# A change to a kernel

A Trainium2 kernel in raw Bass. Each change is traced through the code before it is run; then its result is given, and at the end why.

## The inputs

From the reference program:

~~~python
kernel_name = 'mk_cond_seq_d2_seqx_r8_b1f871'
~~~

The reference program's inputs, by name, type and shape:

~~~text
x: float32 [2, 512, 128]
cond_1024: float32 [2, 128]
L0_cond_norm1_w: float32 [128]
L0_cond_film1_w: float32 [128, 256]
L0_cond_film1_b: float32 [256]
L0_cond_q_w: float32 [128, 128]
L0_cond_q_b: float32 [128]
L0_cond_k_w: float32 [128, 128]
L0_cond_k_b: float32 [128]
L0_cond_v_w: float32 [128, 128]
L0_cond_v_b: float32 [128]
L0_cond_proj_w: float32 [128, 128]
L0_cond_proj_b: float32 [128]
L0_cond_norm2_w: float32 [128]
L0_cond_film2_w: float32 [128, 256]
L0_cond_film2_b: float32 [256]
L0_cond_mlp_w1: float32 [128, 512]
L0_cond_mlp_b1: float32 [512]
L0_cond_mlp_w2: float32 [512, 128]
L0_cond_mlp_b2: float32 [128]
L1_cond_W_ada: float32 [128, 128]
L1_cond_b_ada: float32 [128]
L1_cond_ln1_g: float32 [128]
L1_cond_ln1_b: float32 [128]
L1_cond_Wqkv: float32 [3072, 128]
L1_cond_qn_g: float32 [64]
L1_cond_qn_b: float32 [64]
L1_cond_kn_g: float32 [64]
L1_cond_kn_b: float32 [64]
L1_cond_Wout: float32 [128, 1024]
L1_cond_mlp_g: float32 [128]
L1_cond_mlp_b: float32 [128]
L1_cond_Wgate: float32 [8, 128]
L1_cond_fc1s: float32 [8, 512, 128]
L1_cond_b1s: float32 [8, 512]
L1_cond_fc2s: float32 [8, 128, 512]
L1_cond_b2s: float32 [8, 128]
~~~

## The kernel

This version passes the check below. Parts that the changes do not touch are left out, as marked.

~~~python
from contextlib import ExitStack
import concourse.bass as bass
from concourse import mybir
P = 128
F32 = mybir.dt.float32
F32R = mybir.dt.float32r
BF16 = mybir.dt.bfloat16
I32 = mybir.dt.int32
ALU = mybir.AluOpType
ACT = mybir.ActivationFunctionType
AX = mybir.AxisListType.X
BYTES = {F32: 4, F32R: 4, BF16: 2, I32: 4}
# ... lines 13 to 19 left out
def wait(eng, semaphore, value):
    if isinstance(value, int) and value <= 0:
# ... lines 22 to 25 left out
def film_attention_then_expert_choice(
# ... lines 27 to 30 left out
    B, N, D = x.shape
    TOK = B * N
    TC = TOK // P
    NC = N // P
# ... lines 35 to 41 left out
    CAP = TOK // E
    DC = DD // P
    UNITS = H * B
    PER = 4
    STEPS = UNITS // PER
# ... lines 47 to 49 left out
    CANDS = (1 << DIGIT) - 1
    DIGITS = BITS // DIGIT
    NOWHERE = 255.0
    assert D == P and CAP == P and B == 2 and NC == 4 and HD == 64 and HC == DC == 4 and E == 8
    ctx = ExitStack()
    with ctx:
        class Area:
            def __init__(self, start):
                self.at = start
            def __call__(self, name, shape, dt=F32):
                size = BYTES[dt]
                for n in shape[1:]:
                    size *= n
                t = nc.alloc_sbuf_tensor_at(name, shape, dt, offset=self.at)
                self.at += (size + 31) // 32 * 32
                return t
        def sem(name):
# ... lines 67 to 73 stand in the diff
        ident = keep("ident", [P, P])
        ones_bf = keep("ones_bf", [P, P], BF16)
        before_bf = keep("before_bf", [P, P], BF16)
        iota_row = keep("iota_row", [P, P])
        minus_half = keep("minus_half", [P, TC])
        centring = keep("centring", [P, P])
        minus_ident = keep("minus_ident", [P, P], F32R)
        shift = keep("shift", [P, TC])
        early_rows = keep("early_rows", [EARLY, P])
        late_rows = keep("late_rows", [NROWS - EARLY, P])
        cols = keep("cols", [P, NROWS])
        affine = keep("affine", [P, 3, 2, B])
        silu = keep("silu", [P, 3, B])
        x_att = keep("x_att", [P, TC, D])
        wout_T = keep("wout_T", [P, KC, D])
        wgate_T = keep("wgate_T", [P, E])
        table_call = keep("table_call", [P, 2])
# ... lines 91 to 97 left out
        h_T = early("h_T", [P, TOK])
        h_hi = early("h_hi", [P, TOK], F32R)
        h_lo = early("h_lo", [P, TOK], F32R)
        fc_start = early.at
        sq0 = early("sq0", [P, TC, D])
        xn = early("xn", [P, TC, D])
        mlp_start = early.at
        qT0 = early("qT0", [P, TOK])
        kT0 = early("kT0", [P, TOK])
        v0 = early("v0", [P, TC, D])
        oT0 = early("oT0", [P, TOK])
        u0 = Area(mlp_start)("u0", [P, HC, TOK])
        x_mid = early("x_mid", [P, TC, D])
        p0 = early("p0", [P, 2, N])
# ... lines 112 to 146 left out
        v_s = loop("v_s", [P, PER, NC, D])
        kq32 = loop("kq32", [P, 2, N // 2])
        q_s = loop("q_s", [P, 2, 2, N], F32R)
        k_s = loop("k_s", [P, 2, 2, N], F32R)
        k_low = loop("k_low", [P, 2, 2, N], F32R)
        negmax = loop("negmax", [P, 4])
        probs = loop("probs", [P, 2, N])
# ... lines 154 to 159 left out
        onehot_T = moe("onehot_T", [P, E, TOK], F32R)
# ... lines 161 to 163 left out
        xa_T = moe2("xa_T", [P, TOK])
# ... lines 165 to 169 left out
        sum_T = Area(area_start + 16 * E * D)("sum_T", [P, TOK])
# ... lines 171 to 190 left out
        w_rows = Area(area_start + 20 * E * D)("w_rows", [E, 2, N])
# ... lines 192 to 201 left out
        norm_in, norm_sq, norm_ss, norm_rstd, norm_done, norm_T, h_act, h_dve, h_split = (
            sem(n) for n in ("norm_in", "norm_sq", "norm_ss", "norm_rstd", "norm_done", "norm_T",
                             "h_act", "h_dve", "h_split"))
# ... lines 205 to 213 left out
        qkv_done, sq_done, ss_done, rstd_done, normed, v_taken, v_placed = (
            sem(n) for n in ("qkv_done", "sq_done", "ss_done", "rstd_done", "normed", "v_taken", "v_placed"))
        kqT_done, kq_affine, highs_done, lows_done, q_hi_moved, split_done, o_normed = (
            sem(n) for n in ("kqT_done", "kq_affine", "highs_done", "lows_done", "q_hi_moved", "split_done",
# ... lines 218 to 220 left out
        scores_done, max_done, exp_done, probsT_done, probs_copied, pv_done = (
            sem(n) for n in ("scores_done", "max_done", "exp_done", "probsT_done", "probs_copied", "pv_done"))
        xaT_done, xaT_act, xaT_dve, logits_done, logits_sub, gate_exp, gate_ready = (
            sem(n) for n in ("xaT_done", "xaT_act", "xaT_dve", "logits_done", "logits_sub", "gate_exp",
                             "gate_ready"))
        tn_means, tn_ss, tn_scale, tn_done, tn_high, tn_diff, tn_split = (
            sem(n) for n in ("tn_means", "tn_ss", "tn_scale", "tn_done", "tn_high", "tn_diff", "tn_split"))
        digit_step, cmp_done, count_done = sem("digit_step"), sem("cmp_done"), sem("count_done")
        masks_ready, ranks_done, taken_ready, slots_done, slots_ready, hots_done, gate_split = (
            sem(n) for n in ("masks_ready", "ranks_done", "taken_ready", "slots_done", "slots_ready",
                             "hots_done", "gate_split"))
        fcT_done, fcT_copied = sem("fcT_done"), sem("fcT_copied")
        xg_done, xg_ready, wslot_done, wslot_ready, hotT_done, hotT_copied = (
            sem(n) for n in ("xg_done", "xg_ready", "wslot_done", "wslot_ready", "hotT_done",
                             "hotT_copied"))
        w_rows_done, w_rows_copied = sem("w_rows_done"), sem("w_rows_copied")
        sum_copied, sumT_done = sem("sum_copied"), sem("sumT_done")
# ... lines 238 to 246 stand in the diff
        def kq_from(p):
# ... lines 248 to 262 stand in the diff
                return () if p is None else ((p, p),)
            return ((u + ahead, j + ahead),) if c == chunk else ()
        def attended(b):
            return UNITS - (B - 1 - b) * PER // B
        QK_BANKS, WOUT_BANKS, V_BANKS = 2 * KC // 4, KC // 4, H // 4
        W_BANKS = QK_BANKS + WOUT_BANKS + V_BANKS
        SPLITS = QK_BANKS + V_BANKS
        def weight_bank(n):
            return bank[7] if n < QK_BANKS + WOUT_BANKS else bank[5 + n % 2]
        def weight_part(t, n):
            if n < QK_BANKS:
                kind, h0 = (1, 0)[n * 4 // KC], n * 8 % H
                return t[:, h0:h0 + 8, kind * HD:kind * HD + HD]
            m = n - QK_BANKS - WOUT_BANKS
            h0 = m // 2 * 8
            return t[:, h0:h0 + 8, 2 * HD:2 * HD + D].rearrange("p (k t) d -> p t k d", t=2)[:, m % 2, :, :]
        def weight_psum(n):
# ... lines 280 to 292 left out
        for name, halves in (("kq_g", (kn_g, qn_g)), ("kq_b", (kn_b, qn_b))):
            r = late_at(name)
            for half, v in enumerate(halves):
                late_loads.append((late_rows[r:r + 1, half * HD:half * HD + HD], v.rearrange("(a d) -> a d", a=1)))
        block = ctx.enter_context(nc.Block())
        @block.sync
        def _(sp):
            for dst, src in early_loads:
                sp.dma_start(dst, src).then_inc(early_in, 16)
            sp.dma_start(film1[:, :], film1_w).then_inc(film1_in, 16)
            for t, src in ((wq0, q_w), (wk0, k_w), (wv0, v_w)):
                sp.dma_start(t[:, :], src).then_inc(qkv_in, 16)
            for t, src in ((vb0, v_b), (pb0, proj_b), (mb0, mlp_b2)):
                sp.dma_start(t[:, :], src.rearrange("(a d) -> a d", a=1).to_broadcast([P, D]))\
                  .then_inc(bcast_in, 16)
            sp.dma_start(wada[:, :], W_ada).then_inc(wada_in, 16)
            for dst, src in late_loads:
                sp.dma_start(dst, src).then_inc(late_in, 16)
            sp.dma_start(film2[:, :], film2_w).then_inc(film2_in, 16)
            sp.dma_start(wp0[:, :], proj_w).then_inc(proj_in, 16)
            sp.dma_start(w10[:, :], mlp_w1).then_inc(mlp_in, 16)
            sp.dma_start(w20[:, :, :], mlp_w2.rearrange("(c p) d -> p c d", p=P)).then_inc(mlp_in, 16)
# ... lines 315 to 321 stand in the diff
            sp.dma_start(b2_all[:, :, :], b2s.unsqueeze(0).to_broadcast([P, E, D])).then_inc(fc_in, 16)
            for half in range(2):
                sp.wait_ge(final_ready, half + 1)
                sp.dma_start(out[half].rearrange("(c p) d -> p c d", p=P),
                             final[:, half * NC:half * NC + NC, :]).then_inc(stored, 16)
            sp.wait_ge(stored, 32)
        @block.gpsimd
        def _(pool):
            steps = [0]
            def link(ins):
                steps[0] += 1
                ins.then_inc(pool_step, 1)
                pool.wait_ge(pool_step, steps[0])
            link(pool.memset(ident[:, :], 0.0))
            pool.affine_select(out=ident[:, :], in_=ident[:, :], compare_op=ALU.not_equal, fill=1.0, base=0,
                               pattern=[[-1, P]], channel_multiplier=1).then_inc(consts, 1)
            pool.memset(minus_half[:, :], -0.5).then_inc(consts, 1)
# ... lines 339 to 361 left out
            bias = lambda t: t[:, :].unsqueeze(1).to_broadcast([P, TC, D])
            pool.tensor_tensor(x_in[:, :, :], x_in[:, :, :], bias(pb0), ALU.add).then_inc(xpb_ready, 1)
# ... lines 364 to 371 left out
            def piece_scale(p, lows_before):
                wait(pool, ss_done, p + 1)
                wait(pool, normed, p)
                wait(pool, lows_done, 2 * lows_before)
                pool.tensor_tensor(qk_rstd[:, :, :].rearrange("p c t -> p (c t)"),
                                   qk_ms[:, :, :].rearrange("p c t -> p (c t)"),
                                   minus_half[:, 0:2 * NC], ALU.pow).then_inc(rstd_done, 1)
            def piece_low(p, p_in, scales_before):
                wait(pool, highs_done, p + 1)
                wait(pool, rstd_done, scales_before)
                wait(pool, scores_done, group_unused(p, p_in))
                for lo, dst in ((HD, q_s), (0, k_low)):
                    hi = lo + HD
                    pool.tensor_tensor(piece_at(dst, p_in, lo, hi), kq32[lo:hi, :, :],
                                       piece_at(k_s, p_in, lo, hi).bitcast(F32), ALU.subtract)\
                        .then_inc(lows_done, 1)
            def body(i, last=False):
                for j in range(PER):
                    u = i * PER + j
                    if not (last and j >= PER - 3):
                        piece_scale(u + 3, u + 2)
                    if not (last and j >= PER - 2):
                        piece_low(u + 2, j + 2, UNITS if last else u + 4)
            piece_scale(0, 0)
            piece_scale(1, 0)
            at = slice(NC, TC)
            pool.wait_ge(centre_ready, 1)
            pool.tensor_tensor(xn[:, at, :], x_att[:, at, :], spread(centre[:, at], [P, NC, D]), ALU.add)\
# ... lines 400 to 411 stand in the diff
            pool.wait_ge(tn_ss, TC)
            link(pool.tensor_scalar(meansq[:, :], sumsq[:, :], 1.0 / D, EPS1, ALU.mult, ALU.add))
            link(pool.tensor_tensor(rstd[:, :], meansq[:, :], minus_half[:, :], ALU.pow))
            pool.tensor_tensor(shift[:, :], centre[:, :], rstd[:, :], ALU.mult).then_inc(tn_scale, 1)
        @block.scalar
        def _(act):
            act.dma_start(x_in[:, :, :], x.rearrange("b (c p) d -> p (b c) d", p=P)).then_inc(x_loaded, 16)
            act.dma_start(wqkv_raw[:, :, :], Wqkv.rearrange("(c p) d -> p c d", p=P)).then_inc(wqkv_in, 16)
            act.wait_ge(x_loaded, 16)
            def square(src, b):
                act.activation(sq0[:, b * NC:b * NC + NC, :], src[:, b * NC:b * NC + NC, :], ACT.Square)\
                   .then_inc(norm_sq, 1)
            square(x_in, 0)
            square(x_in, 1)
            act.wait_ge(cols_ready, 1)
            act.activation(silu[:, 0, :], cols[:, 0:B], ACT.Exp, scale=-1.0).then_inc(cond_exp, 1)
            def into_h(k):
                act.wait_ge(norm_T, 2 * k + 1)
                if k < 2:
                    act.wait_ge(affine_ready, k + 1)
                act.activation(h_T[:, 0:N], bank[1][:, :], ACT.Identity, bias=affine[:, k, 1, 0:1],
                               scale=affine[:, k, 0, 0:1]).then_inc(h_act, 1)
            into_h(0)
            for b in range(B):
                act.wait_ge(qkv0_done, 3 * b + 2)
                act.activation(kT0[:, b * N:b * N + N], bank[5 + b][:, :], ACT.Identity, bias=col("k_b"))\
# ... lines 438 to 451 left out
            for g in range(TC):
                act.wait_ge(max0_done, g + 1)
                wait(act, pT0_done, g - 1)
                act.activation(p0[:, g % 2, :], bank[1 + g % 2][:, :], ACT.Exp, bias=soft0[:, g, 0:1],
# ... lines 456 to 471 left out
            def gelu0(n):
                b, c = n // HC, n % HC
                act.wait_ge(u0_done, n + 1)
                act.activation(u0[:, c, b * N:b * N + N], bank[3 + n % 2][:, :], ACT.Gelu,
                               bias=col("mlp_b1", c)).then_inc(gelu0_done, 1)
# ... lines 477 to 483 left out
            square(xn, 0)
            for n in range(HC, 2 * HC):
                gelu0(n)
            act.wait_ge(norm_T, 5)
            for half in range(2):
                act.activation(h_T[:, half * (N // 2):(half + 1) * (N // 2)],
                               bank[1][:, half * (N // 2):(half + 1) * (N // 2)], ACT.Identity,
                               bias=affine[:, 2, 1, 0:1], scale=affine[:, 2, 0, 0:1]).then_inc(h_act, 1)
            act.activation(table_call[:, 0:1], minus_half[:, 0:1], ACT.Exp)
            def piece_in(p, p_in):
                wait(act, qkv_done, p + 1)
                wait(act, sq_summed, p)
                qkv = in_banks(p)
                act.activation(qk_sq[:, :, :, :].rearrange("p c t d -> p c (t d)"), qkv[:, :, 0:2 * HD],
                               ACT.Square).then_inc(sq_done, 1)
                wait(act, v_placed, p - 1)
                act.activation(v_new[:, p_in % 2, :, :], qkv[:, :, 2 * HD:2 * HD + D], ACT.Copy)\
                   .then_inc(v_taken, 1)
# ... lines 502 to 508 left out
            def piece_affine(p):
                wait(act, kqT_done, p + 1)
                if not (isinstance(p, int) and p == 1):
                    wait(act, lows_done, 2 * p)
                act.activation(kq_from(p).rearrange("p h n -> p (h n)"), bank[5][:, :], ACT.Identity,
                               bias=col("kq_b"), scale=col("kq_g")).then_inc(kq_affine, 1)
# ... lines 515 to 523 left out
            def chunk_exp(g, u, c, j):
# ... lines 525 to 528 left out
                act.activation(probs[:, c % 2, :], bank[c % 2][:, :], ACT.Exp, bias=negmax[:, c:c + 1],
                               accum_out=row_sum[:, j % 2, c:c + 1]).then_inc(exp_done, 1)
            def copy_probs(g, c):
                wait(act, probsT_done, g + 1)
                wait(act, pv_done, g - 1)
                act.activation(probs_T[:, c % 2, :, :].rearrange("p c n -> p (c n)"), bank[2 + c % 2][:, :],
                               ACT.Copy).then_inc(probs_copied, 1)
            def body(i, first=False, last=False):
                for j in range(PER):
                    u = i * PER + j
                    start = first and j == 0
                    for c in range(NC):
                        g = u * NC + c
                        if not (last and j >= PER - 3):
                            for p, p_in in due("enter", first, u, j, c, 0, 3):
                                piece_in(p, p_in)
                        if not (last and j >= PER - 2):
                            for p, _ in due("affine", first, u, j, c, 1, 2):
                                piece_affine(p)
# ... lines 548 to 557 stand in the diff
            piece_in(0, 0)
            piece_in(1, 1)
            piece_place(0, 0)
            piece_place(1, 1)
            piece_affine(0)
            q_high(0)
            piece_affine(1)
            act.wait_ge(norm_in, 2)
# ... lines 566 to 572 stand in the diff
            body(STEPS - 1, last=True)
            copy_probs(UNITS * NC - 2, 0)
            copy_probs(UNITS * NC - 1, 1)
            for b in range(B):
                act.wait_ge(o_normed, attended(b))
                for t in range(b * NC, b * NC + NC):
                    act.activation(tn_sq[:, t, :], x_att[:, t, :], ACT.Identity, scale=-1.0 / D,
                                   accum_out=centre[:, t:t + 1]).then_inc(tn_means, 1)
                if b == 0:
                    act.wait_ge(xaT_done, 1)
                    act.activation(xa_T[:, 0:N], bank[6], ACT.Copy).then_inc(xaT_act, 1)
            act.wait_ge(logits_sub, 1)
            act.activation(gate_x[:, :, :], gate_x[:, :, :], ACT.Exp).then_inc(gate_exp, 1)
            act.activation(table_call[:, 1:2], minus_half[:, 0:1], ACT.Gelu_apprx_tanh)
            act.wait_ge(tn_means, TC)
            for t in range(TC):
                act.activation(tn_sq[:, t, :], x_att[:, t, :], ACT.Square, bias=centre[:, t:t + 1],
# ... lines 590 to 597 left out
            for t in range(TC):
                act.activation(tn[:, t, :], x_att[:, t, :], ACT.Identity, bias=shift[:, t:t + 1],
                               scale=rstd[:, t:t + 1]).then_inc(tn_done, 1)
            for half in range(2):
                at = slice(half * NC, half * NC + NC)
                act.wait_ge(tn_done, NC * (half + 1))
# ... lines 604 to 614 left out
            for c in range(TC):
                if c == TC - 1:
                    for q in range(2):
                        act.wait_ge(xg_done, q + 1)
                        act.activation(xg[:, 4 * q:4 * q + 4, :].rearrange("p e n -> p (e n)"),
                                       bank[1 + q][:, :], ACT.Identity, bias=col("mlp_b"),
                                       scale=col("mlp_g")).then_inc(xg_ready, 1)
# ... lines 622 to 626 left out
            for e in range(E):
                act.wait_ge(fc1_done, e + 1)
                wait(act, fc2_done, e - 1)
                for c in range(DC):
                    last = act.activation(ug[:, e % 2, c, :], bank[1 + e % 2][:, c * CAP:c * CAP + CAP],
                                          ACT.Gelu_apprx_tanh, bias=col("b1s", e * DC + c))
                last.then_inc(gelu_done, 1)
            act.wait_ge(sum_done, 1)
            act.activation(sum_T[:, 0:N], bank[7], ACT.Copy).then_inc(sum_copied, 1)
        @block.vector
        def _(dve):
# ... lines 638 to 642 left out
            def sum_squares(k, b):
                dve.wait_ge(norm_sq, 2 * k + b + 1)
                at = slice(b * NC, b * NC + NC)
                dve.tensor_reduce(sumsq[:, at], sq0[:, at, :], AX, ALU.add).then_inc(norm_ss, 1)
            def scaled(k, b, src):
                dve.wait_ge(norm_rstd, 2 * k + b + 1)
                at = slice(b * NC, b * NC + NC)
                dve.tensor_tensor(xn[:, at, :], src[:, at, :], spread(rstd[:, at], [P, NC, D]), ALU.mult)\
                   .then_inc(norm_done, 1)
            def into_h(k):
                dve.wait_ge(norm_T, 2 * k + 2)
                dve.tensor_scalar(h_T[:, N:TOK], bank[2][:, :], affine[:, k, 0, 1:2], affine[:, k, 1, 1:2],
                                  ALU.mult, ALU.add).then_inc(h_dve, 1)
            sum_squares(0, 0)
            sum_squares(0, 1)
# ... lines 658 to 663 left out
            scaled(0, 0, x_in)
            def film_affine(k, film, fb, w):
                link(dve.tensor_scalar(affine[:, k, 0, :], film[:, 0:B], col(fb), 1.0, ALU.add, ALU.add))
                dve.tensor_scalar(affine[:, k, 0, :], affine[:, k, 0, :], col(w), None, ALU.mult)
                link(dve.tensor_scalar(affine[:, k, 1, :], film[:, B:2 * B], col(fb, 1), None, ALU.add))
# ... lines 669 to 671 left out
            scaled(0, 1, x_in)
# ... lines 673 to 678 left out
            def late_affine():
                dve.wait_ge(ada_done, 1)
                film_affine(1, bank[0], "film2_b", "norm2_w")
                for b in range(B):
                    dve.tensor_copy(affine[:, 2, 0, b:b + 1], col("ln1_g"))
                link(dve.tensor_scalar(affine[:, 2, 1, :], bank[0][:, 8:8 + B], col("b_ada"), col("ln1_b"),
# ... lines 685 to 688 left out
            for b in range(B):
                dve.wait_ge(qkv0_done, 3 * b + 1)
                dve.tensor_scalar(qT0[:, b * N:b * N + N], bank[3 + b][:, :], col("q_b"), float(D) ** -0.5,
# ... lines 692 to 696 left out
            def attended0(b):
                dve.wait_ge(o0_done, NC * (b + 1))
                dve.tensor_copy(oT0[:, b * N:b * N + N], bank[5 + b][:, :]).then_inc(o0_copied, 1)
# ... lines 700 to 730 left out
            sum_squares(1, 0)
            attended0(1)
            scaled(1, 0, x_mid)
            batch_out0(1)
            weights_low(QK_BANKS + WOUT_BANKS)
            sum_squares(1, 1)
            weights_low(QK_BANKS + WOUT_BANKS + 1)
            scaled(1, 1, x_mid)
# ... lines 739 to 748 left out
            def split_h(lo, hi):
                at = slice(lo, hi)
                link(dve.tensor_copy(h_hi[:, at], h_T[:, at]))
                dve.tensor_tensor(h_lo[:, at], h_T[:, at], h_hi[:, at].bitcast(F32), ALU.subtract)\
                   .then_inc(h_split, 1)
# ... lines 754 to 756 left out
            dve.tensor_tensor(xn[:, at, :], x_att[:, at, :], spread(centre[:, at], [P, NC, D]), ALU.add)\
               .then_inc(norm_in, 1)
            sum_squares(2, 0)
            scaled(2, 0, xn)
            for half in range(2):
                dve.wait_ge(h_act, 3 + half)
                split_h(half * (N // 2), (half + 1) * (N // 2))
            def piece_ss(p):
                wait(dve, sq_done, p + 1)
                dve.tensor_reduce(qk_ss[:, :, :], qk_sq[:, :, :, :], AX, ALU.add).then_inc(sq_summed, 1)
                wait(dve, sq_summed, p + 1)
                wait(dve, rstd_done, p)
                dve.tensor_scalar(qk_ms[:, :, :], qk_ss[:, :, :], 1.0 / HD, EPS1, ALU.mult, ALU.add)\
                   .then_inc(ss_done, 1)
            def piece_norm(p, p_in):
                wait(dve, rstd_done, p + 1)
                wait(dve, v_taken, p + 1)
                wait(dve, kqT_done, p - 1)
                dve.tensor_tensor(qk_n[:, p_in % 2, :, :, :],
                                  in_banks(p)[:, :, 0:2 * HD].rearrange("p c (t d) -> p c t d", d=HD),
                                  spread(qk_rstd[:, :, :], [P, NC, 2, HD]), ALU.mult).then_inc(normed, 1)
            def piece_high(p, p_in):
                wait(dve, kq_affine, p + 1)
# ... lines 780 to 782 left out
                if isinstance(p, int) and p < 2:
# ... lines 784 to 786 left out
            def piece_low(p, p_in):
                wait(dve, lows_done, 2 * p + 2)
                wait(dve, q_hi_moved, p + 1)
                dve.tensor_copy(piece_at(k_s, p_in, HD, P), piece_at(k_s, p_in, 0, HD).bitcast(F32))\
                   .then_inc(split_done, 1)
            def lows_here(p):
                for lo, dst in ((HD, q_s), (0, k_low)):
                    hi = lo + HD
                    dve.tensor_tensor(piece_at(dst, p, lo, hi), kq_from(p)[lo:hi, :, :],
                                      piece_at(k_s, p, lo, hi).bitcast(F32), ALU.subtract).then_inc(lows_done, 1)
# ... lines 797 to 800 left out
            def unit_out(u, slot, b):
                o = bank[4][:, :].rearrange("p (c d) -> p c d", d=D)
                wait(dve, pv_done, 4 * u + 4)
                dve.reciprocal(o_rec[:, :], row_sum[:, slot, :]).then_inc(o_rec_done, 1)
                wait(dve, o_rec_done, u + 1)
                wait(dve, o_normed, u)
                for c in range(NC):
                    at = x_att[:, b * NC + c, :]
                    last = dve.scalar_tensor_tensor(out=at, in0=o[:, c, :], scalar=o_rec[:, c:c + 1], in1=at,
                                                    op0=ALU.mult, op1=ALU.add)
                last.then_inc(o_normed, 1)
            def body(i, first=False, last=False):
                for j in range(PER):
                    u = i * PER + j
                    start = first and j == 0
                    for c in range(NC):
                        g = u * NC + c
# ... lines 818 to 830 stand in the diff
                        if not (last and j >= PER - 3):
                            for p, _ in due("total", first, u, j, c, 0, 3):
                                piece_ss(p)
# ... lines 834 to 843 stand in the diff
            dve.wait_ge(ss_done, 1)
            piece_ss(1)
            piece_norm(0, 0)
            block_out(1)
            dve.tensor_scalar(centre[:, NC:TC], centre[:, NC:TC], 1.0 / D, None, ALU.mult).then_inc(centre_ready, 1)
# ... lines 849 to 857 stand in the diff
            body(STEPS - 1, last=True)
            unit_out(UNITS - 1, 1, B - 1)
            dve.wait_ge(o_normed, UNITS)
            for c in range(CANDS):
                start = (c + 1) << (BITS - DIGIT)
                dve.memset(offset[:, 0, c, :], float(start)).then_inc(digit_step, 1)
                dve.memset(cand[:, c, :], start).then_inc(digit_step, 1)
            dve.memset(thr[:, :], 0).then_inc(digit_step, 1)
            dve.wait_ge(xaT_done, 2)
            dve.tensor_copy(xa_T[:, N:TOK], bank[6]).then_inc(xaT_dve, 1)
            logits = bank[7][:, 0:TC * E].rearrange("p (c e) -> p c e", e=E)
            dve.wait_ge(logits_done, 1)
            link(dve.tensor_reduce(gate_m[:, 0, :], logits, AX, ALU.max))
            dve.tensor_tensor(gate_x[:, :, :], logits, spread(gate_m[:, 0, :], [P, TC, E]), ALU.subtract)\
               .then_inc(logits_sub, 1)
            dve.wait_ge(gate_exp, 1)
            link(dve.tensor_reduce(gate_m[:, 0, :], gate_x[:, :, :], AX, ALU.add))
# ... lines 875 to 879 left out
            def settle(n, slot):
                done = INITS + OPS * n
                dve.wait_ge(digit_step, done - 1)
                for half in range(2):
                    at = slice(half * NC, half * NC + NC)
# ... lines 885 to 901 left out
                with nc.allow_low_precision(reason="whole numbers, at most 7 times a power of two"):
# ... lines 903 to 962 left out
            dve.tensor_copy(sum_T[:, N:TOK], bank[5][:, :]).then_inc(sum_copied, 1)
            for half in range(2):
                dve.wait_ge(sumT_done, half + 1)
                dve.tensor_tensor(final[:, half * NC:half * NC + NC, :], x_att[:, half * NC:half * NC + NC, :],
                                  bank[1 + half][:, :].rearrange("p (c d) -> p c d", d=D), ALU.add)\
                   .then_inc(final_ready, 1)
        @block.tensor
        def _(pe):
            def turn4(dst, srcs):
                for n, s in enumerate(srcs):
                    last = pe.transpose(dst[:, n * P:n * P + P], s, ident[:, :])
                return last
# ... lines 975 to 981 left out
                    last = pe.matmul(dst[:, B * part:B * part + B], w[:, part * D:part * D + D],
                                     cols[:, 0:B], start=True, stop=True)
                return last
            film_products(bank[4], film1).then_inc(film1_done, 1)
            def late_turns():
                pe.wait_ge(late_in, 16 * len(late_loads))
                pe.wait_ge(wada_in, 16)
                pe.wait_ge(v0_ready, 2)
                pe.transpose(bank[0][:, 0:NROWS - EARLY], late_rows[:, :],
                             ident[0:NROWS - EARLY, 0:NROWS - EARLY])
                pe.transpose(bank[0][:, P:2 * P], wada[:, :], ident[:, :]).then_inc(cols_T, 1)
            def late_products():
                pe.wait_ge(cols_ready, 2)
                pe.wait_ge(film2_in, 16)
                pe.wait_ge(silu_ready, 1)
                film_products(bank[0], film2)
                pe.matmul(bank[0][:, 8:8 + B], wada_T[:, :], silu[:, 2, :], start=True, stop=True)\
# ... lines 999 to 1005 stand in the diff
            pe.wait_ge(qkv_in, 48)
            pe.wait_ge(affine_ready, 1)
            pe.wait_ge(h_act, 1)
            for b in range(B):
                hb = h_T[:, b * N:b * N + N]
                if b == 1:
                    pe.wait_ge(h_dve, 1)
                pe.matmul(bank[3 + b][:, :], wq0[:, :], hb, start=True, stop=True).then_inc(qkv0_done, 1)
                pe.matmul(bank[5 + b][:, :], wk0[:, :], hb, start=True, stop=True).then_inc(qkv0_done, 1)
                for c in range(NC):
                    last = pe.matmul(bank[(7, 0)[b]][:, c * D:c * D + D],
                                     h_T[:, (b * NC + c) * P:(b * NC + c + 1) * P], wv0[:, :],
                                     start=True, stop=True)
                last.then_inc(qkv0_done, 1)
            def scores0(g):
                b = g // NC
# ... lines 1022 to 1024 left out
                pe.matmul(bank[1 + g % 2][:, :], qT0[:, g * P:g * P + P], kT0[:, b * N:b * N + N],
                          start=True, stop=True).then_inc(s0_done, 1)
            def turn0(g):
# ... lines 1028 to 1031 left out
                turn4(bank[3 + g % 2], [p0[:, g % 2, c * P:c * P + P] for c in range(NC)]).then_inc(pT0_done, 1)
# ... lines 1033 to 1049 left out
            def make_weights(n):
# ... lines 1051 to 1055 left out
                elif n <= QK_BANKS + WOUT_BANKS:
# ... lines 1057 to 1062 left out
                elif n < QK_BANKS + WOUT_BANKS:
# ... lines 1064 to 1066 left out
                    last = turn4(dst, [wout[:, (at + c) * P:(at + c + 1) * P] for c in range(4)])
# ... lines 1068 to 1098 left out
            def up0(n):
                b, c = n // HC, n % HC
                wait(pe, gelu0_done, n - 1)
                pe.matmul(bank[3 + n % 2][:, :], w10[:, c * P:c * P + P], h_T[:, b * N:b * N + N],
# ... lines 1103 to 1112 left out
                    last.then_inc(y0_done, 1)
            turn_norm(1, 0)
            pe.wait_ge(mlp_in, 32)
            pe.wait_ge(h_act, 2)
            for n in range(HC):
                up0(n)
            turn_norm(1, 1)
            down0(0, range(NC))
            for n in range(QK_BANKS + WOUT_BANKS + 2, W_BANKS):
                make_weights(n)
            pe.wait_ge(w_split, SPLITS)
            pe.transpose(bank[6][:, 0:E], wgate[:, :], ident[0:E, 0:E]).then_inc(wT_done, 1)
            pe.wait_ge(h_dve, 2)
            for n in range(HC, 2 * HC):
                up0(n)
            turn_norm(2, 0)
            down0(1, range(NC // 2))
# ... lines 1130 to 1142 stand in the diff
            def turn_piece(p, p_in):
                wait(pe, normed, p + 1)
                wait(pe, kq_affine, p)
                turn4(bank[5], [qk_n[:, p_in % 2, 2 * c + h, :, :].rearrange("p t d -> p (t d)")
                                for h in range(2) for c in range(2)]).then_inc(kqT_done, 1)
            def scores(g, u, c, j):
                if c == 0:
                    wait(pe, split_done, u + 2 - j % 2)
                wait(pe, exp_done, g - 1)
                at, slot, h = slice(c * P, c * P + P), j // 2, j % 2
                pe.matmul(bank[c % 2][:, :], q_s[:, slot, h, at], k_s[:, slot, h, :], start=True, stop=False)
                pe.matmul(bank[c % 2][:, :], q_s[:, slot, h, at], k_low[:, slot, h, :],
                          start=False, stop=True).then_inc(scores_done, 1)
            def turn_probs(g, c):
                wait(pe, exp_done, g + 1)
                wait(pe, probs_copied, g - 1)
                turn4(bank[2 + c % 2], [probs[:, c % 2, k * P:k * P + P] for k in range(NC)])\
                    .then_inc(probsT_done, 1)
            def mix(g, u, c, slot):
                wait(pe, probs_copied, g + 1)
                if c == 0:
                    wait(pe, v_placed, u + 2 - slot % 2)
                    wait(pe, o_normed, u)
                for k in range(NC):
                    last = pe.matmul(bank[4][:, c * D:c * D + D], probs_T[:, c % 2, k, :],
                                     v_s[:, slot, k, :], start=(k == 0), stop=(k == NC - 1))
                last.then_inc(pv_done, 1)
            def body(i, first=False, last=False):
                for j in range(PER):
                    u = i * PER + j
# ... lines 1173 to 1189 stand in the diff
                            back = u if c == 3 else u - 1
                            mix(g - 3, back, (c + 1) % NC, j if c == 3 else (j - 1) % PER)
            project(0, 0, 0)
            pe.wait_ge(h_split, 2)
            project(1, 1, 0)
# ... lines 1195 to 1200 stand in the diff
            body(STEPS - 1, last=True)
            G = UNITS * NC
            turn_probs(G - 2, 0)
            mix(G - 3, UNITS - 1, 1, PER - 1)
            turn_probs(G - 1, 1)
            mix(G - 2, UNITS - 1, 2, PER - 1)
            mix(G - 1, UNITS - 1, 3, PER - 1)
            def turn_tokens(b):
                pe.wait_ge(o_normed, attended(b))
                if b:
                    pe.wait_ge(xaT_act, 1)
                turn4(bank[6], [x_att[:, b * NC + c, :] for c in range(NC)]).then_inc(xaT_done, 1)
            def logits(b):
                pe.wait_ge((xaT_act, xaT_dve)[b], 1)
                for c in range(b * NC, b * NC + NC):
                    last = pe.matmul(bank[7][:, c * E:c * E + E], xa_T[:, c * P:c * P + P], wgate_T[:, :],
                                     start=True, stop=True)
# ... lines 1218 to 1223 left out
            def turn_experts(n):
# ... lines 1225 to 1227 left out
                turn4(bank[1 + n % 4], src).then_inc(fcT_done, 1)
# ... lines 1229 to 1268 left out
            for c in range(TC):
# ... lines 1270 to 1279 left out
                for q in range(2):
                    if c:
                        pe.wait_ge(hotT_copied, 2 * c - 1 + q)
                    turn4(bank[5 + q], [onehot[:, c, 4 * q + e, :].bitcast(F32) for e in range(4)])\
# ... lines 1284 to 1315 left out
            def scatter(e):
# ... lines 1317 to 1319 left out
                for b, dst in enumerate((bank[7], bank[5])):
                    for n, part in enumerate((y_hi, y_lo)):
                        last = pe.matmul(dst[:, :], part[:, e, :], onehot_T[:, e, b * N:b * N + N],
# ... lines 1323 to 1343 left out
            for b in range(B):
                pe.wait_ge(sum_copied, b + 1)
                turn4(bank[1 + b], [sum_T[:, (b * NC + c) * P:(b * NC + c + 1) * P] for c in range(NC)])\
# ... lines 1347 to 1367 left out
~~~

## The check

Each version is built for the chip and then run in the instruction-level simulator with its race detector on. The run must end, and the outputs must be finite and agree with the reference within bounds. A version can fail by a data race, a semaphore race, a deadlock, NaN or inf, wrong values, a read of memory that it has not written, or a refusal by the build. The simulator fills memory that was never written with NaN and refuses most reads of bytes that still belong to an earlier tile.

## Change 1, to the kernel above

~~~diff
--- before.py
+++ after.py
@@ -67,7 +67,9 @@
             return ctx.enter_context(nc.semaphore(name))
         pair0 = ctx.enter_context(nc.psum_tensor("pair0", [P, 2, 512], F32))
         bank = [pair0[:, 0, :], pair0[:, 1, :]]
-        bank += [ctx.enter_context(nc.psum_tensor(f"bank{i}", [P, 512], F32)) for i in range(2, 6)]
+        bank += [ctx.enter_context(nc.psum_tensor(f"bank{i}", [P, 512], F32)) for i in range(2, 4)]
+        pair4 = ctx.enter_context(nc.psum_tensor("pair4", [P, 2, 512], F32))
+        bank += [pair4[:, 0, :], pair4[:, 1, :]]
         pair = ctx.enter_context(nc.psum_tensor("pair", [P, 2, 512], F32))
         bank += [pair[:, 0, :], pair[:, 1, :]]
         keep = Area((nc.sbuf_base + 31) // 32 * 32)
@@ -238,9 +240,10 @@
         fc1_done, gelu_done, fc2_done, y_ready, sum_done, final_ready, stored = (
             sem(n) for n in ("fc1_done", "gelu_done", "fc2_done", "y_ready", "sum_done", "final_ready",
                              "stored"))
+        def banks_of(p):
+            return {1: pair0, 3: pair4}.get(p, pair) if isinstance(p, int) else pair
         def in_banks(p):
-            two = pair0 if isinstance(p, int) and p == 1 else pair
-            return two[:, :, :].rearrange("p a (c w) -> p (a c) w", c=2)
+            return banks_of(p)[:, :, :].rearrange("p a (c w) -> p (a c) w", c=2)
         def piece_at(t, p_in, lo=0, hi=P):
             half = p_in % 2 * (N // 2)
             return t[lo:hi, p_in // 2 % 2, :, half:half + N // 2]
@@ -248,15 +251,15 @@
             return probs[:, 0, :].rearrange("p (h n) -> p h n", h=2) if isinstance(p, int) and p == 1 else kq32[:, :, :]
         def group_unused(p, p_in):
             return 4 * (p - 2) if p_in % 2 == 0 else 4 * (p - 3)
-        OPENING = dict(turn={(1, 0): 2, (1, 2): 3, (2, 2): 4, (3, 1): 5},
-                       project={(0, 3): 2, (1, 0): 3, (1, 3): 4, (2, 2): 5, (3, 1): 6, (3, 3): 7},
-                       enter={(1, 0): 2, (1, 1): 3, (2, 0): 4, (2, 3): 5, (3, 2): 6},
-                       affine={(1, 1): 2, (1, 3): 3, (2, 3): 4, (3, 2): 5},
-                       place={(1, 1): 2, (1, 3): 3, (2, 3): 4, (3, 3): 5},
-                       total={(0, 3): 2, (1, 1): 3, (2, 0): 4, (2, 3): 5, (3, 2): 6},
-                       norm={(0, 3): 2, (1, 2): 3, (2, 1): 4, (3, 0): 5, (3, 3): 6},
-                       high={(1, 1): 2, (1, 3): 3, (2, 3): 4, (3, 2): 5},
-                       low={(1, 3): 2, (3, 0): 4, (3, 3): 5})
+        OPENING = dict(turn={(0, 3): 2, (1, 0): 3, (2, 0): 4, (3, 0): 5},
+                       project={(0, 3): 4, (1, 3): 5, (2, 3): 6, (3, 3): 7},
+                       enter={(1, 0): 4, (2, 0): 5, (3, 0): 6},
+                       affine={(1, 0): 2, (1, 1): 3, (2, 1): 4, (3, 1): 5},
+                       place={(0, 3): 2, (1, 3): 3, (2, 3): 4, (3, 3): 5},
+                       total={(1, 0): 4, (2, 0): 5, (3, 0): 6},
+                       norm={(0, 1): 3, (1, 2): 4, (2, 2): 5, (3, 2): 6},
+                       high={(1, 0): 2, (1, 1): 3, (2, 1): 4, (3, 1): 5},
+                       low={(1, 2): 2, (1, 3): 3, (2, 3): 4, (3, 3): 5})
         def due(step, opening, u, j, c, chunk, ahead):
             if opening:
                 p = OPENING[step].get((j, c))
@@ -315,7 +318,7 @@
             sp.dma_start(wout[:, :], Wout).then_inc(wout_in, 16)
             sp.dma_start(wgate[:, :], Wgate).then_inc(wout_in, 16)
             sp.wait_ge(qkv_done, 1)
-            sp.wait_ge(h_split, 3)
+            sp.wait_ge(h_split, 4)
             sp.wait_ge(wT_copied, W_BANKS + 1)
             sp.dma_start(fc1_raw[:, :, :, :], fc1s.rearrange("e (c p) d -> p e c d", p=P)).then_inc(fc_in, 16)
             sp.dma_start(fc2_raw[:, :, :], fc2s.rearrange("e d h -> d e h")).then_inc(fc_in, 16)
@@ -400,12 +403,7 @@
                 .then_inc(norm_in, 1)
             norm_scale(2, 1, EPS1)
             piece_scale(2, 2)
-            piece_scale(3, 2)
-            piece_low(2, 2, 4)
-            piece_scale(4, 4)
-            for p in (4, 5):
-                piece_scale(p + 1, p)
-                piece_low(p, p, p + 2)
+            body(0)
             with pool.Fori(1, STEPS - 1) as i:
                 body(i)
             body(STEPS - 1, last=True)
@@ -548,10 +546,6 @@
                         if not (start and c < 2):
                             copy_probs(g - 2, c)
                         chunk_exp(g, u, c, j)
-                        if start and c == 0:
-                            act.wait_ge(norm_T, 6)
-                            act.activation(h_T[:, N:TOK], bank[5][:, :], ACT.Identity, bias=affine[:, 2, 1, 1:2],
-                                           scale=affine[:, 2, 0, 1:2]).then_inc(h_act, 1)
                         if not (last and j >= PER - 2):
                             for p, p_in in due("place", first, u, j, c, 3, 2):
                                 piece_place(p, p_in)
@@ -566,7 +560,14 @@
             square(xn, 1)
             k_low_beside(0)
             q_high(1)
+            act.wait_ge(norm_T, 6)
+            for half in range(2):
+                at = half * (N // 2)
+                act.activation(h_T[:, N + at:N + at + N // 2], bank[2][:, at:at + N // 2], ACT.Identity,
+                               bias=affine[:, 2, 1, 1:2], scale=affine[:, 2, 0, 1:2]).then_inc(h_act, 1)
             k_low_beside(1)
+            piece_in(2, 2)
+            piece_in(3, 3)
             body(0, first=True)
             with act.Fori(1, STEPS - 1) as i:
                 body(i)
@@ -818,13 +819,6 @@
                         if c == 3 and not start:
                             unit_out(u - 1, (j + 1) % 2, (j + 3) // 2 % 2)
                         chunk_max(g, c)
-                        if start and c == 0:
-                            scaled(2, 1, xn)
-                        if start and c == 1:
-                            dve.wait_ge(h_act, 5)
-                            split_h(N, TOK)
-                        if first and j == 1 and c == 3:
-                            piece_low(2, 2)
                         if not (last and j >= PER - 2):
                             for p, p_in in due("high", first, u, j, c, 1, 2):
                                 piece_high(p, p_in)
@@ -834,10 +828,7 @@
                         if not (last and j >= PER - 3):
                             for p, p_in in due("norm", first, u, j, c, 2, 3):
                                 piece_norm(p, p_in)
-                        if first and j == 1 and c == 3:
-                            lows_here(3)
-                            piece_low(3, 3)
-                        elif not (last and j >= PER - 2):
+                        if not (last and j >= PER - 2):
                             for p, p_in in due("low", first, u, j, c, 3, 2):
                                 piece_low(p, p_in)
             piece_ss(0)
@@ -849,9 +840,17 @@
             piece_norm(1, 1)
             piece_high(0, 0)
             lows_here(0)
+            sum_squares(2, 1)
             piece_high(1, 1)
-            sum_squares(2, 1)
+            scaled(2, 1, xn)
             lows_here(1)
+            for half in range(2):
+                dve.wait_ge(h_act, 5 + half)
+                split_h(N + half * (N // 2), N + (half + 1) * (N // 2))
+            piece_ss(2)
+            dve.wait_ge(ss_done, 3)
+            piece_ss(3)
+            piece_norm(2, 2)
             body(0, first=True)
             with dve.Fori(1, STEPS - 1) as i:
                 body(i)
@@ -999,7 +998,7 @@
                   .then_inc(ada_done, 1)
             def turn_norm(k, b):
                 pe.wait_ge(norm_done, 2 * k + b + 1)
-                turn4(bank[5 if k == 2 and b else 1 + b], [xn[:, b * NC + c, :] for c in range(NC)])\
+                turn4(bank[1 + b], [xn[:, b * NC + c, :] for c in range(NC)])\
                     .then_inc(norm_T, 1)
             turn_norm(0, 0)
             turn_norm(0, 1)
@@ -1130,13 +1129,13 @@
             pe.wait_ge(h_split, 1)
             pe.wait_ge(wT_copied, W_BANKS + 1)
             def project(p, p_in, head):
-                if not (isinstance(p, int) and p == 1):
+                if not (isinstance(p, int) and p in (1, 3)):
                     wait(pe, normed, p)
                     wait(pe, v_taken, p)
                 for c in range(2):
                     at = (p_in // 2 % 2 * NC + p_in % 2 * 2 + c) * P
                     for n, (h_part, w_part) in enumerate(((h_hi, w_hi), (h_hi, w_lo), (h_lo, w_hi))):
-                        last = pe.matmul((pair0 if isinstance(p, int) and p == 1 else pair)[:, c, :], h_part[:, at:at + P],
+                        last = pe.matmul(banks_of(p)[:, c, :], h_part[:, at:at + P],
                                          w_part[:, bass.ds(head, 2), :].rearrange("p h w -> p (h w)"),
                                          start=(n == 0), stop=(n == 2))
                 last.then_inc(qkv_done, 1)
@@ -1173,17 +1172,14 @@
                     for c in range(NC):
                         g = u * NC + c
                         scores(g, u, c, j)
-                        if first and j == 0 and c == 1:
-                            pe.wait_ge(kq_affine, 2)
-                            turn_norm(2, 1)
+                        if first and j == 0 and c == 3:
+                            pe.wait_ge(normed, 4)
                         if not (last and j >= PER - 2):
                             for p, p_in in due("turn", first, u, j, c, 0, 2):
                                 turn_piece(p, p_in)
                         if not (first and j == 0 and c < 2):
                             turn_probs(g - 2, c % 2)
                         if not last:
-                            if first and j == 0 and c == 3:
-                                pe.wait_ge(h_split, 3)
                             for p, p_in in due("project", first, u, j, c, 3, 4):
                                 project(p, p_in, p // PER * 2 if first else 2 * i + 2)
                         if not (first and j == 0 and c < 3):
@@ -1195,6 +1191,12 @@
             down0(1, range(NC // 2, NC))
             turn_piece(0, 0)
             turn_piece(1, 1)
+            turn_norm(2, 1)
+            pe.wait_ge(h_split, 3)
+            project(2, 2, 0)
+            pe.wait_ge(kq_affine, 2)
+            pe.wait_ge(h_split, 4)
+            project(3, 3, 0)
             body(0, first=True)
             with pe.Fori(1, STEPS - 1) as i:
                 body(i)
~~~

### Trace

1. Hunks in order.
- PSUM: `pair4` [P,2,512] replaces separate banks 4 and 5.
- `banks_of` sends piece 1 to `pair0`, piece 3 to `pair4`, all others to `pair`.
- `OPENING` has new (j,c) slots for every step kind.
- SP: the `h_split` wait before the fc loads goes from 3 to 4.
- Pool: `body(0)` replaces the hand-unrolled opening.
- ACT: the batch-1 h_T write leaves the body; it comes before it in two halves, from bank 2. `piece_in(2)` and `piece_in(3)` follow.
- DVE: scaled(2,1), split_h, the special `piece_low` calls and `lows_here(3)` leave the body. The prologue gains two half splits, `piece_ss(2)`, `piece_ss(3)`, `piece_norm(2, 2)`.
- PE: `turn_norm(2,1)` goes to bank 2; `project(2,2,0)` and `project(3,3,0)` move before the body; piece 3 skips the waits in `project`; a wait `normed >= 4` is added at (0,3).

2. PSUM space: 2+1+1+2+2 = 8 banks of 2 KiB, exactly the eight per partition that the Trainium skill's PSUM page gives. Entries 4 and 5 are now APs, like entries 0, 1, 6 and 7; the printed uses slice with `[:, :]` or column ranges, legal on an AP. `in_banks` views `pair4` as it viewed `pair0`.

3. Prologue, batch-1 norm. DVE now runs `sum_squares(2, 1)` before `piece_high(1, 1)`. Can that cycle? It needs norm_sq 6, from ACT `square(xn, 1)`, which follows `piece_affine(1)` and norm_in 2. `piece_affine(1)` needs kqT_done 2; PE gets there with normed 2 (DVE `piece_norm(1, 1)`, earlier) and kq_affine 1. Pool reaches norm_in 2 after `piece_scale(1, 0)`, needing ss_done 2 and normed 1. No cycle. `scaled(2,1)` needs norm_rstd 6 from Pool, which needs norm_ss 6. This closes.

4. `turn_norm(2,1)` waits norm_done 6 and writes bank 2. ACT waits norm_T 6 and writes tokens 512..767, then 768..1023 of h_T, raising h_act to 5 and 6. DVE waits 5+half; h_split becomes 3 and 4. Old readers of h_T's second half are PE `up0`, earlier in PE order. Bank 2 is next written by `turn_probs(0)`, after PE has waited h_split 4, which follows h_act 6. ACT reads bank 2 before `k_low_beside(1)`, and DVE issues `lows_here(1)` before its h_act wait, so neither printed order crosses the other. The bodies of `k_low_beside` and `q_high` are left out.

5. Project indices. Piece 2: at = (1*4+0+c)*128, tokens 512..767, covered by h_split 3. Piece 3: (4+2+c)*128, tokens 768..1023, covered by h_split 4. Piece 2 overwrites `pair` after normed 2 and v_taken 2, so piece 0 has been read. Piece 3 skips these waits: who last held banks 4 and 5? Bank 5 held turn_piece(1), read by `piece_affine(1)`; `pe.wait_ge(kq_affine, 2)` closes it. One earlier use of bank 4 is `up0`, read by `gelu0` earlier on ACT; h_split 4 follows h_act 6, which ACT issues after those. Earlier readers on DVE such as `block_out(1)` precede the split as well.

6. Pieces 2 and 3 entering. ACT `piece_in(2)`: qkv_done 3, sq_summed 2, v_placed 1. DVE `piece_ss(2)`: sq_done 3, rstd_done 2, then ss_done 3. Pool `piece_scale(2, 2)`: ss_done 3, normed 2, lows_done 4, supplied by `lows_here(0)` and `lows_here(1)`. ACT `piece_in(3)`: qkv_done 4, sq_summed 3, v_placed 2. DVE `piece_ss(3)`: sq_done 4 and rstd_done 3, so qk_ms is not overwritten under Pool. `piece_norm(2, 2)`: rstd_done 3, v_taken 3, kqT_done 1. Pool `body(0)` begins with `piece_scale(3, 2)`: ss_done 4, normed 3, lows 4. No cycle.

7. Body, j=0. DVE (0,1) `piece_norm(3)`: rstd_done 4, v_taken 4, kqT_done 2; normed becomes 4. PE writes banks 0, 1, 0 for scores and bank 2 for turn_probs(0) meanwhile, none in `pair4`. At (0,3) PE waits normed 4, then writes bank 5 (`turn_piece(2)`), `pair` (`project(4)`) and bank 4 (mix(0)). Is ACT's read of `pair4` also over? normed 4 comes after v_taken 4, so yes, and the bank conflict the PSUM page warns of cannot occur. `project(4)` head is 4//4*2 = 2; piece 2 was normed at 3.

8. j=1. ACT (1,0): `piece_in(4)` needs qkv_done 5, sq_summed 4, v_placed 3, the last from place 2 at ACT (0,3). `piece_affine(2)`: kqT_done 3, lows_done 4. PE (1,0) `turn_piece(3)` needs kq_affine 3, which ACT issues before waiting in copy_probs. DVE (1,0): `piece_high(2)`, `piece_ss(4)` with rstd_done 4. Pool `piece_low(2)`: highs_done 3, rstd_done 4; lows become 6. ACT (1,1) `piece_affine(3)`: kqT_done 4 and lows 6, so kq32 is free; no special view is needed for piece 3. Pool `piece_scale(4, 3)` then feeds DVE (1,2) `piece_norm(4)`; `piece_low(2)` gives split_done 3, and (1,3) gives 4 after lows 8. PE `project(5)` at (1,3) needs normed 5, issued at DVE (1,2).

9. j=2, 3. scores(8) needs split_done 4: present. `turn_piece(4)`: normed 5, kq_affine 4. `piece_in(5)`: qkv_done 6, v_placed 4 from (1,3). Piece 4's operands overwrite slot 0 after scores_done 4*(4-2)=8, covering units 0 and 1; Pool waits for it. `piece_norm(5)` at (2,2) follows ss_done 6 at (2,0); `project(6)` at (2,3) has normed 6. At (3,x): norm 6, project 7, low 5. Loop entry u=4 needs split_done 6, normed 7 for turn 6 and qkv_done 8 for piece 7: all reached.

10. Counts and loads. Pool increments `lows_done` only after waiting 4, so the DVE and Pool increments do not mix. SP waits h_split 4; by then sq0 and xn have had their batch-1 reads through norm_T 6, so the fc load stays behind them.

11. The riskiest new access is `project(3,3,0)` writing banks 4 and 5 with no normed wait, and their reuse at (0,3). It is closed by `pe.wait_ge(kq_affine, 2)`, `pe.wait_ge(h_split, 4)` and `pe.wait_ge(normed, 4)`. No cycle or unordered access was found in the printed lines; the remaining doubt sits in the omitted helper bodies. The forecast is a pass.

Verdict before the run: it passes the check (chance of passing: 84 in 100).

### Result

The version passed the check. It also gave the right result on a Trainium2 chip.

## Why change 1 passed

A near version failed with a data race:

~~~text
PsumBankConflict: PSUM bank conflict (core 0): PE WRITE(pair4) and the earlier DVE READ(pair4) both use PSUM bank 5, partitions 0-31, and nothing orders them: the earlier instruction is DVE instruction #107 and engine PE is only synchronized with DVE instructions through #106.
Prior Instruction I-1435 : DVE TensorTensor wait:S[kqT_done]>=2 out=[dt.float32@qk_n_112_set+512:[[1024, 128], [1, 512]]] in=[dt.float32@pair4_set:[[1024, 128], [256, 4], [1, 128]], dt.float32@qk_rstd_111_set:[[8, 128], [1, 8], [0, 64]]] op=AluOpType.mult  update:S[normed]++1
[cut]
~~~

From that version to this one:

~~~diff
--- before.py
+++ after.py
@@ -1173,4 +1173,6 @@
                         g = u * NC + c
                         scores(g, u, c, j)
+                        if first and j == 0 and c == 3:
+                            pe.wait_ge(normed, 4)
                         if not (last and j >= PER - 2):
                             for p, p_in in due("turn", first, u, j, c, 0, 2):
~~~

Piece 3's projection now lies in `pair4`, which is banks 4 and 5. `turn_piece` still writes `bank[5]`, so its turn of piece 2 at j=0, c=3 overwrites half of piece 3's projection. Its own waits are too weak: with p=2 they ask `normed` 3 and `kq_affine` 2, while `piece_norm(3)`, the DVE reader of that projection, raises `normed` to 4. The line that holds is `pe.wait_ge(normed, 4)`, placed before `turn_piece` at that chunk. It also stands ahead of the first `mix`, which writes `bank[4]`.

The near version lacks only that wait. Its message names I-1435, a DVE multiply reading `pair4` with `wait:S[kqT_done]>=2` and `update:S[normed]++1`. Those fit `piece_norm(3)`, since the wait is p - 1. PE was synchronized only through #106, one short of that #107. The PE instruction is not printed; `turn_piece(2)` is the likely writer, because `mix` uses bank 4.

The message gives the rule: one PSUM bank, two engines, no order. The Trainium skill's PSUM page agrees that such overlap is an error. ACT's reads are covered too, because `piece_norm` waits `v_taken` 4. In the old kernel piece 3 lay in `pair`, so bank 5 held no piece's projection.

The trace in hindsight. The forecast was right. Step 7 decided it: it put `piece_norm(3)` at (0,1), the bank 5 write at (0,3), and `normed` 4 between them; step 11 named the same line. The recount agrees: `turn_piece(2)` alone waits `normed` 3, and the added wait asks 4. Step 4 left `k_low_beside` and `q_high` open and step 5 leaned on the unprinted body of `block_out`; the pass settles these for the simulator, and the chip run reports the right result. Step 9's `split_done` counts also rest partly on left-out lines for the first two pieces.

To carry over. When a piece's projection is moved into PSUM banks that another step reuses, check that the next writer of each bank waits for that piece's last reader, not for an earlier piece's count of the same semaphore.
